# A change to a kernel

A Trainium2 kernel in raw Bass. Each change is traced through the code before it is run; then its result is given, and at the end why.

## The inputs

From the reference program:

~~~python
kernel_name = 'mk_lm_tower_d1_tok_ids256_r4_ae6283'
~~~

The reference program's inputs, by name, type and shape:

~~~text
x: int32 [2, 2048]
L0_tok_shared_embedding: float32 [12504, 64]
L0_tok_hash_weights_table: float32 [25000, 2]
L0_attn_Q: float32 [8, 64, 64]
L0_attn_E: float32 [8, 64, 64]
L0_ffn_ln1_w: float32 [64]
L0_ffn_ln2_w: float32 [64]
L0_ffn_wq: float32 [64, 64]
L0_ffn_wk: float32 [32, 64]
L0_ffn_wv: float32 [32, 64]
L0_ffn_wo: float32 [64, 64]
L0_ffn_router_w: float32 [8, 64]
L0_ffn_w1: float32 [8, 170, 64]
L0_ffn_w2: float32 [8, 64, 170]
L0_ffn_w3: float32 [8, 170, 64]
~~~

## The kernel

This version passes the check below. Parts that the changes do not touch are left out, as marked.

~~~python
from contextlib import ExitStack
import concourse.bass as bass
from concourse import mybir
F32 = mybir.dt.float32
BF16 = mybir.dt.bfloat16
I32 = mybir.dt.int32
U32 = mybir.dt.uint32
ALU = mybir.AluOpType
ACT = mybir.ActivationFunctionType
AX = mybir.AxisListType.X
P = 128
C = 64
NB, T = 2, 2048
BLK = 512
TPB = BLK // P
NBLK = NB * T // BLK
BPS = T // BLK
NT = NB * T // P
LH = 8
NPAIR = LH // 2
NH, NKV, HD = 4, 2, 16
VW = 32
NQK = (NH + NKV) * HD
NTERM = 6
KSC = NTERM * HD
KROWS = KSC + 3
QPART = [0, 0, 1, 1, 0, 2]
KPART = [0, 1, 0, 1, 2, 0]
NE, HID = 8, 170
EW = 32
NHID = NE * HID
NKT = (NHID + P - 1) // P
HASHP, HASHM, IC, NSPECIAL, VOCAB = 100003, 12500, 4, 4, 25000
HASH_A, HASH_B = (12345, 20011), (6789, 54321)
EPS_LN, EPS_RMS = 1e-5, 1e-6
NEG = -1e30
def at(n, k=1, per=1):
    return per * n + k + 1
def wait(eng, s, value):
    if not (isinstance(value, int) and value < 2):
        eng.wait_ge(s, value)
def bcast(ap, n):
    return ap.unsqueeze(len(ap.shape)).to_broadcast([*ap.shape, n])
def program(nc, ids, table, hash_w, lq, le, ln1, ln2, wqk, wrot, wv, wo, wr, w1, w3, w2, sel, cos, sin, out):
    with ExitStack() as ctx:
        def sb(name, shape, dt=F32):
            return ctx.enter_context(nc.sbuf_tensor(name, shape, dt))
        sems = []
        def sem(name, first=1):
            s = ctx.enter_context(nc.semaphore(name))
            if first:
                sems.append(s)
            return s
        ps = ctx.enter_context(nc.psum_tensor("ps", [P, 8, 512], F32))
        bank = [ps[:, i, :] for i in range(8)]
        parts_dram = nc.dram_tensor("qk_parts", (NBLK, NQK, 3, BLK), BF16, kind="Internal").ap()
# ... lines 57 to 63 left out
        Vn = sb("Vn", [P, NT, NKV * VW])
# ... lines 65 to 81 left out
        AB = sb("AB", [P, 2, BLK], BF16)
# ... lines 83 to 98 left out
        def weight3(name, n):
            return sb(name, [P, 3, n], BF16)
# ... lines 101 to 117 left out
        pexp = sb("pexp", [P, 2, NH, BLK])
# ... lines 119 to 130 left out
        WT = rp[:, :, :].bitcast(BF16).rearrange("p a (s t) -> p (a s) t", s=2)
# ... lines 132 to 139 left out
        rows_ok = sem("rows_ok")
        gathered = sem("gathered", first=0)
        emb_used = sem("emb_used")
        var_r = [sem(f"var_r{i}") for i in range(3)]
        xr_ok, x1_ok, split_ok, stacked, ab_ok = ([sem(f"{x}{i}") for i in range(2)] for x in ("xr_ok", "x1_ok", "split_ok", "stacked", "ab_ok"))
        sd_r = [sem(f"sd_r{i}") for i in range(3)]
        rr_ok, sum_ok = sem("rr_ok"), sem("sum_ok")
# ... lines 147 to 158 left out
        out_done = sem("out_done")
        qs_free = sem("qs_free")
        mx_ps, mx_ok, m3_ok, mt_ps, mrow_ok, m_in = sem("mx_ps"), sem("mx_ok"), sem("m3_ok"), sem("mt_ps"), sem("mrow_ok"), sem("m_in")
        st_ps, exp_ok, pv_ok = sem("st_ps"), sem("exp_ok"), sem("pv_ok")
        yT_ps, yT_ok, yn_ps, yn_ok = sem("yT_ps"), sem("yT_ok"), sem("yn_ps"), sem("yn_ok")
        xb_ok, xb1_ok, sb_ok, stb, abb_ok = sem("xb_ok"), sem("xb1_ok"), sem("sb_ok"), sem("stb"), sem("abb_ok")
        wo_ps, wo_ok = sem("wo_ps"), sem("wo_ok")
        var2_ok, sd2_ok = sem("var2_ok"), sem("sd2_ok")
        lg_ps, lg_ok, lm_ok, pe_ok, w_ok = sem("lg_ps"), sem("lg_ok"), sem("lm_ok"), sem("pe_ok"), sem("w_ok")
        WT_ps, WT_ok = sem("WT_ps"), sem("WT_ok")
        gu_ps, wb_ps, sg_ok, hu_ok, hh_ok, w2_done = sem("gu_ps"), sem("wb_ps"), sem("sg_ok"), sem("hu_ok"), sem("hh_ok"), sem("w2_done")
        eT_ok, en_ps, en_ok, fin_ok = sem("eT_ok"), sem("en_ps"), sem("en_ok"), sem("fin_ok")
        block = ctx.enter_context(nc.Block())
        outv = out.rearrange("b (t p) c -> p (b t) c", p=P)
        WEIGHTS = [(lq, lq3, NPAIR * P), (wqk, wqk3[:, :, 0:NQK], NQK), (wrot, wqk3[:, :, NQK:], NQK), (wv, wv3, NKV * HD),
                   (wo, wo3, C), (wr, wr3, NE), (w1, w13, NHID), (w3, w33, NHID)]
        WEIGHTS_A = 4
        STEPS = [(i, s) for i in range(NBLK) for s in range(TPB * (i % BPS + 1))]
        LAST = [max(g for g, (i, _) in enumerate(STEPS) if i == k) for k in range(NBLK)]
        UNITS = [(j, t, h, c) for j in range(NBLK) for t in range(TPB) for h in range(NH) for c in range(j % BPS + 1)]
        U_END = [sum(1 for u in UNITS if u[0] <= j) for j in range(NBLK)]
        def plan_units():
            due = [(LAST[j - 1] - 2, U_END[j]) for j in range(2, NBLK)]
            done, out = U_END[1], []
            for g in range(len(STEPS)):
                ahead = [-(-(u - done) // (d - g)) for d, u in due if d > g]
                n = max([0, *ahead])
                out.append((done, done + n))
                done += n
            return out
        IN_STEP = plan_units()
        EVENTS = [[] for _ in range(len(STEPS) + 8)]
        for j in range(2, NBLK):
            g = next(g for g, (_, u) in enumerate(IN_STEP) if u >= U_END[j])
            EVENTS[g + 1].append(("row", j))
        for i in range(NBLK):
            for d, e in enumerate(("norm", "y_copy", "y_stack", "y_product", "y_sum")):
                EVENTS[LAST[i] + 1 + d].append((e, i))
        ROOT = LAST[BPS - 1] + 6
        EVENTS[ROOT].append(("root", 0))
        EVENTS[ROOT + 1].append(("inverse", 0))
        for i, g in enumerate((2, 5, 10, 13)):
            for d, e in enumerate(("x_norm", "x_copy", "x_stack", "x_product", "x_keep")):
                EVENTS[ROOT + g + d].append((e, i))
        for d, e in ((20, "top_exp"), (21, "top_two")):
            EVENTS[ROOT + d].append((e, 0))
        for i in range(BPS):
            EVENTS[ROOT + 28 + i].append(("turn", i))
        EVENTS[-1] += [("root", 1), ("inverse", 1)]
        EVENTS_C = [[(e, i) for i in range(BPS + 2 * n, BPS + 2 * n + 2) for e in ("x_norm", "x_copy", "x_stack", "x_product", "x_keep")]
                    for n in range(2)]
        EVENTS_C.append([("top_exp", 1), ("top_two", 1)])
        EVENTS_C.append([("turn", i) for i in range(BPS, NBLK)])
        ROUND = {(e[0], i): r for r, (e, i) in enumerate([x for ev in (*EVENTS, *EVENTS_C) for x in ev if x[0] in ("y_copy", "x_copy")])}
        @block.sync
        def _(sp):
            for s in sems:
                sp.sem_inc(s, 1)
            sp.dma_start(xid[:, :], ids).then_inc(consts_in, 16)
            sp.dma_start(leS[:, :, :], le).then_inc(consts_in, 16)
            sp.dma_start(ln1b[:, :], ln1.to_broadcast([P, C])).then_inc(consts_in, 16)
            sp.dma_start(ln2b[:, :], ln2.to_broadcast([P, C])).then_inc(consts_in, 16)
            sp.dma_start(w2S[:, :, :], w2).then_inc(consts_in, 16)
            sp.dma_start(selb[:, :], sel).then_inc(consts_in, 16)
            def load_weights(first, last):
                for i in range(first, last):
                    src, _, n = WEIGHTS[i]
                    wait(sp, weight_free, at(i - 1))
                    sp.dma_start(wtmp[:, 0:n], src).then_inc(weight_in, 16)
            load_weights(0, WEIGHTS_A)
            with sp.Fori(0, NBLK) as n:
                sp.wait_ge(rope_ok, at(n, 0, 2))
                sp.dma_start(csb[:, 0, :], cos[:, bass.ts(n, BLK)]).then_inc(cs_in, 16)
                sp.dma_start(csb[:, 1, :], sin[:, bass.ts(n, BLK)]).then_inc(cs_in, 16)
                sp.wait_ge(parts_ok, at(n))
                sp.dma_start(parts_dram[bass.ts(n, 1), :, :, :].rearrange("a p s t -> (a p) s t"), qkp[:, :, :]).then_inc(parts_out, 16)
                sp.wait_ge(parts_out, at(n, 16, 16))
                for g in range(NTERM):
                    src = parts_dram[bass.ts(n, 1), 0:NH * HD, QPART[g], :].rearrange("a (h d) t -> d (a h) t", d=HD)
                    sp.dma_start(Qs[g * HD:(g + 1) * HD, bass.ts(n, 1), :, :].rearrange("p a h t -> p (a h) t"), src).then_inc(qk_in, 16)
                    src = parts_dram[bass.ts(n, 1), NH * HD:NQK, KPART[g], :].rearrange("a (h d) t -> d (a h) t", d=HD)
                    sp.dma_start(Ks[g * HD:(g + 1) * HD, bass.ts(n, 1), :, :].rearrange("p a h t -> p (a h) t"), src).then_inc(qk_in, 16)
            sp.wait_ge(qk_in, at(NBLK - 1, 12 * 16, 12 * 16))
            load_weights(WEIGHTS_A, len(WEIGHTS))
            with sp.Fori(0, NBLK) as n:
                sp.wait_ge(fin_ok, at(n))
                sp.dma_start(outv[:, bass.ts(n, TPB), :], fin[:, :, :]).then_inc(out_done, 16)
            sp.wait_ge(out_done, at(NBLK - 1, 16, 16))
        @block.gpsimd
        def _(pool):
            nc.gpsimd.memset(ident[:, :], 0.0)
            nc.gpsimd.memset(keep_t_ge_u[:, :], 1.0)
            nc.gpsimd.memset(Vn[:, :, :], 0.0)
            pool.drain()
            nc.gpsimd.memset(Ks[KSC:KROWS, :, :, :], 1.0)
# ... lines 254 to 273 left out
            def gather(n):
                wait(pool, emb_used, at(n, 0))
                for t in range(TPB):
                    for h in range(2):
                        pool.indirect_dma_start(emb[:, t, h, :], None, table,
                                                bass.IndirectOffsetOnAxis(ap=rows[:, n * TPB + t, h:h + 1], axis=0)).then_inc(gathered, 16)
                    pool.indirect_dma_start(embw[:, t, :], None, hash_w,
                                            bass.IndirectOffsetOnAxis(ap=rows[:, n * TPB + t, 2:3], axis=0)).then_inc(gathered, 16)
            def rotated(n):
                pool.wait_ge(rope_ok, at(n, 2, 2))
                wait(pool, parts_out, at(n, 0, 16))
                g.tensor_tensor(rp[:, 0, :], rp[:, 1, :], rp[:, 2, :], ALU.add)
                g.tensor_tensor(qkp[:, 0, :], rp[:, 1, :], rp[:, 2, :], ALU.add).then_inc(sum_ok, 1)
                pool.drain()
                g.tensor_tensor(rp[:, 3, :], rp[:, 0, :], qkp[:, 0, :], ALU.subtract)
                g.tensor_tensor(qkp[:, 1, :], rp[:, 0, :], qkp[:, 0, :], ALU.subtract)
                pool.drain()
                g.tensor_tensor(qkp[:, 2, :], rp[:, 3, :], qkp[:, 1, :], ALU.subtract).then_inc(parts_ok, 1)
# ... lines 292 to 313 left out
        def _(act):
            a = nc.scalar
            def split_copies(n, i, src):
                act.wait_ge(xr_ok[i], at(n))
                if i == 0:
                    wait(act, stacked[0], at(n - 1))
                    wait(act, stacked[1], at(n - 2))
                else:
                    if isinstance(n, int) and n == NBLK - 1:
                        act.wait_ge(stacked[1], at(n - 1))
                    else:
                        act.wait_ge(stacked[0], at(n + 1))
                a.activation(Sx[:, :, 0:C], src, ACT.Copy)
                a.activation(Sx[:, :, 2 * C:3 * C], src, ACT.Copy).then_inc(x1_ok[i], 1)
            def sqrt(n, i):
                act.wait_ge(var_r[i], at(n))
                a.activation(st[:, 2 + i, :], st[:, 2 + i, :], ACT.Sqrt).then_inc(sd_r[i], 1)
            def evac_ab(n, i):
                act.wait_ge(stacked[i], at(n))
                if i == 0:
                    wait(act, v_ps, at(n - 2))
                elif not (isinstance(n, int) and n == NBLK - 1):
                    act.wait_ge(qh_ps, at(n + 1, NPAIR, NPAIR))
                else:
                    act.wait_ge(v_ps, at(n - 1))
                a.activation(AB[:, :, :], bank[0].bitcast(BF16).rearrange("p (s t) -> p s t", s=2), ACT.Copy).then_inc(ab_ok[i], 1)
            def g_copy(n, c):
                act.wait_ge(g_ps, at(n, c + 1, TPB))
                a.activation(Gs[:, :, c * P:(c + 1) * P], bank[6 + c % 2].rearrange("p (a t) -> p a t", a=NPAIR),
                             ACT.Copy).then_inc(g_ok, 1)
            def v_copy(n):
                act.wait_ge(v_ps, at(n))
                act.wait_ge(v_ps, 1)
                a.activation(Vn[:, bass.ts(n, TPB), :].rearrange("p t (g w) -> p t g w", g=NKV)[:, :, :, 0:HD],
                             bank[1][:, 0:TPB * NKV * HD].rearrange("p (t g d) -> p t g d", t=TPB, g=NKV),
                             ACT.Copy).then_inc(v_ok, 1)
# ... lines 350 to 384 left out
            v_copy(NBLK - 1)
            def row(j):
                act.wait_ge(mt_ps, at(j))
                wait(act, m_in, at(j, 0, 48))
                a.activation(mrow[:, :], bank[6].bitcast(BF16)[0:3 * NH * TPB, 0:P], ACT.Copy).then_inc(mrow_ok, 1)
                act.wait_ge(mrow_ok, at(j))
                for g in range(3):
                    act.dma_start(Qs[KSC + g:KSC + g + 1, j, :, :].rearrange("p h (i t) -> p (h i) t", t=P),
                                  mrow[g * NH * TPB:(g + 1) * NH * TPB, :]).then_inc(m_in, 16)
            def norm(i):
                act.wait_ge(pv_ok, at(LAST[i]))
                wait(act, yn_ps, at(i - 1))
                a.activation(yT[:, :], bank[7], ACT.Copy).then_inc(yT_ok, 1)
            def first_split(r, src):
                wait(act, stb, at(r - 1))
                a.activation(Sx[:, :, 0:C], src, ACT.Copy)
                a.activation(Sx[:, :, 2 * C:3 * C], src, ACT.Copy).then_inc(xb1_ok, 1)
            def y_copy(i):
                act.wait_ge(yn_ok, at(i))
                first_split(ROUND["y", i], y_all[:, i * TPB:(i + 1) * TPB, :])
            def x_copy(i):
                act.wait_ge(xb_ok, at(i))
                first_split(ROUND["x", i], hn[:, :, :])
            def stack_copy(r, dst, misc):
                act.wait_ge(stb, at(r))
                a.activation(dst, bank[misc].bitcast(BF16).rearrange("p (s t) -> p s t", s=2), ACT.Copy).then_inc(abb_ok, 1)
            def y_stack(i):
                wait(act, wo_ps, at(i - 1))
                stack_copy(ROUND["y", i], AB[:, :, :], 6)
            def x_stack(i):
                stack_copy(ROUND["x", i], ABf[:, i, :, :], 6 if i < BPS else 7)
            def root(b):
                act.wait_ge(var2_ok, at(b))
                part = var2[:, b * (T // P):(b + 1) * (T // P)]
                a.activation(part, part, ACT.Sqrt).then_inc(sd2_ok, 1)
            def top_exp(b):
                act.wait_ge(lm_ok, at(b))
                part = slice(b * (T // P), (b + 1) * (T // P))
                a.activation(pr[:, part, :], lg[:, part, :], ACT.Exp).then_inc(pe_ok, 1)
            def turn(i):
                act.wait_ge(WT_ps, at(i))
                a.activation(WT[:, i, :], bank[6 if i < BPS else 7].bitcast(BF16)[0:3 * EW, 0:BLK], ACT.Copy).then_inc(WT_ok, 1)
            does = {"row": row, "norm": None, "y_copy": y_copy, "x_copy": x_copy, "y_stack": y_stack, "x_stack": x_stack,
                    "root": root, "top_exp": top_exp, "turn": turn}
            def events(found):
                for e, i in found:
                    if does.get(e):
                        does[e](i)
            row(0)
            row(1)
            act.wait_ge(parts_ok, at(NBLK - 1))
            for g, (i, s) in enumerate(STEPS):
                off = max(0, s - TPB * (i % BPS)) * P
                for hp in range(2):
                    act.wait_ge(st_ps, at(g, hp + 1, 2))
                    wait(act, pv_ok, at(g - 2))
                    a.activation(pexp[:, g % 2, 2 * hp:2 * hp + 2, off:], ps[:, 2 * hp:2 * hp + 2, off:], ACT.Exp,
                                 scale=float(HD) ** -0.5).then_inc(exp_ok, 1)
                events(EVENTS[g])
                if g == LAST[i]:
                    norm(i)
            for found in EVENTS[len(STEPS):]:
                events(found)
            def finish_copy(n):
                act.wait_ge(w2_done, at(n, NKT, NKT))
                wait(act, en_ps, at(n - 1))
                a.activation(yT[:, :], bank[6], ACT.Copy).then_inc(eT_ok, 1)
            def experts(n, q, found=()):
                for j in range(NKT):
                    m = min(P, NHID - j * P)
                    slot = (q + j) % 2
                    act.wait_ge(gu_ps, at(n, j + 1, NKT))
                    wait(act, hu_ok, at(n, j - 1, NKT))
                    a.activation(sg[0:m, slot, :], bank[slot][0:m, :], ACT.Silu).then_inc(sg_ok, 1)
                    if j == 0 and not (isinstance(n, int) and n == 0):
                        finish_copy(n - 1)
                    events(found[2 * j:2 * j + 2])
                events(found[2 * NKT:])
            experts(0, 0, EVENTS_C[0])
            experts(1, 1, EVENTS_C[1])
            experts(2, 0, EVENTS_C[2])
            experts(3, 1, EVENTS_C[3])
            with act.Fori(2, NBLK // 2) as p:
                experts(2 * p, 0)
# ... lines 469 to 471 left out
        def _(dve):
# ... lines 473 to 479 left out
            for s in range(1, NB + 1):
                v.memset(keep[:, s * BPS - 1:s * BPS], 0.0)
            dve.wait_ge(consts_in, at(0, 96, 16))
            v.tensor_scalar(dig[:, 0, :], xid[:, :], 63, None, ALU.bitwise_and)
            v.tensor_scalar(dig[:, 1, :], xid[:, :], 6, 63, ALU.logical_shift_right, ALU.bitwise_and)
            v.tensor_scalar(dig[:, 2, :], xid[:, :], 12, None, ALU.logical_shift_right)
            dve.drain()
            def reduce_mod(m):
# ... lines 488 to 535 left out
            def mean_square(n, i, x, eps):
                v.tensor_tensor(sq[:, :, :], x, x, ALU.mult)
                dve.drain()
                v.tensor_reduce(st[:, 1, :], sq[:, :, :], AX, ALU.add)
                dve.drain()
                v.tensor_scalar(st[:, 2 + i, :], st[:, 1, :], 1.0 / C, eps, ALU.mult, ALU.add).then_inc(var_r[i], 1)
            def inverse(n, i):
                dve.wait_ge(sd_r[i], at(n))
                v.reciprocal(st[:, 2 + i, :], st[:, 2 + i, :])
                dve.drain()
            def center(dst, x):
                v.tensor_reduce(st[:, 0, :], x, AX, ALU.add)
                dve.drain()
                v.tensor_scalar(st[:, 0, :], st[:, 0, :], -1.0 / C, None, ALU.mult)
                dve.drain()
                v.tensor_tensor(dst, x, bcast(st[:, 0, :], C), ALU.add)
                dve.drain()
            def split_rest(n, i, x):
                dve.wait_ge(x1_ok[i], at(n))
                v.tensor_tensor(res[:, :, :], x, Sx[:, :, 0:C], ALU.subtract)
                v.tensor_tensor(Sx[:, :, C:2 * C], x, Sx[:, :, 0:C], ALU.subtract)
                dve.drain()
                v.tensor_tensor(Sx[:, :, 3 * C:4 * C], res[:, :, :], Sx[:, :, C:2 * C], ALU.subtract).then_inc(split_ok[i], 1)
                dve.drain()
            def block_of(x, n):
                return x[:, bass.ds(n * TPB, TPB), :]
            def prep_embed(n):
                h0 = block_of(h_all, n)
                dve.wait_ge(gathered, 16 * 3 * TPB * (n + 1))
                v.tensor_tensor(t2[:, :, :, :], emb[:, :, :, :], bcast(embw[:, :, :], C), ALU.mult).then_inc(emb_used, 1)
                dve.drain()
                v.tensor_tensor(h0, t2[:, :, 0, :], t2[:, :, 1, :], ALU.add)
                dve.drain()
                center(xp, h0)
                mean_square(n, 0, xp, EPS_LN)
            def prep_norm(n):
                inverse(n, 0)
                v.tensor_tensor(rn[:, :, :], xp, bcast(st[:, 2, :], C), ALU.mult).then_inc(xr_ok[0], 1)
                dve.drain()
                split_rest(n, 0, rn[:, :, :])
            def post_add(n):
                h = block_of(h_all, n).rearrange("p (s m) d -> p m s d", s=2)
                dve.wait_ge(on_ps, at(n))
                v.tensor_tensor(h, h, bank[5][:, 0:2 * P].rearrange("p (m s d) -> p m s d", m=2, s=2), ALU.add).then_inc(on_ok, 1)
                dve.drain()
            def post_center(n):
                center(xc[:, :, :], block_of(h_all, n))
                mean_square(n, 1, xc[:, :, :], EPS_LN)
            def post_norm(n):
                inverse(n, 1)
                v.tensor_tensor(block_of(x_all, n), xc[:, :, :], bcast(st[:, 3, :], C), ALU.mult)
                dve.drain()
                mean_square(n, 2, block_of(x_all, n), EPS_RMS)
            def post_split(n):
                inverse(n, 2)
                v.tensor_tensor(xc[:, :, :], block_of(x_all, n), bcast(st[:, 4, :], C), ALU.mult)
                dve.drain()
                v.tensor_tensor(hn[:, :, :], xc[:, :, :], ln1b[:, :].unsqueeze(1).to_broadcast([P, TPB, C]), ALU.mult).then_inc(xr_ok[1], 1)
                dve.drain()
                split_rest(n, 1, hn[:, :, :])
            def post_rotate(n):
                dve.wait_ge(qk_ps, at(n))
                dve.wait_ge(cs_in, at(n, 32, 32))
                wait(dve, sum_ok, at(n, 0))
                v.tensor_tensor(rp[:, 1, :], bank[2][0:NQK, :], csb[:, 0, :], ALU.mult).then_inc(rope_ok, 1)
                v.tensor_tensor(rp[:, 2, :], bank[3][0:NQK, :], csb[:, 1, :], ALU.mult).then_inc(rope_ok, 1)
            def omega_mask(n, c):
                for e in range(2):
                    dve.wait_ge(om_ps, at(n, 2 * c + e + 1, 2 * TPB))
                    wait(dve, g_ps, at(n, c, TPB))
                    v.tensor_tensor(om[:, e, :, :], bank[4 + e].rearrange("p (a t) -> p a t", a=NPAIR),
                                    keep_t_ge_u[:, :].unsqueeze(1).to_broadcast([P, NPAIR, P]), ALU.mult).then_inc(om_ok, 1)
            def double_r(n):
                wait(dve, g_ps, at(n, 0, TPB))
                v.tensor_copy(rr[:, :, 0:C], rn[:, :, :]).then_inc(rr_ok, 1)
                v.tensor_copy(rr[:, :, C:2 * C], rn[:, :, :]).then_inc(rr_ok, 1)
# ... lines 612 to 656 left out
            post_norm(NBLK - 1)
            def maxima(first, last):
                for u in range(first, last):
                    j, t, h, c = UNITS[u]
                    k = j % BPS
                    w = BLK if c < k else (t + 1) * P
                    dve.wait_ge(mx_ps, at(u))
                    v.tensor_reduce(mxc[:, h, t, c:c + 1], bank[4 + u % 2][:, 0:w], AX, ALU.max).then_inc(mx_ok, 1)
                    if u + 1 < U_END[j]:
                        continue
                    dve.drain()
                    if k:
                        v.tensor_reduce(mneg[:, 0, :], mxc[:, :, :, 0:k + 1].rearrange("p h i c -> p (h i) c"), AX, ALU.max, negate=True)
                    else:
                        v.tensor_scalar(mneg[:, 0, :], mxc[:, :, :, 0].rearrange("p h i -> p (h i)"), -1.0, None, ALU.mult)
                    dve.drain()
                    wait(dve, mt_ps, at(j - 1))
                    v.tensor_copy(m3[:, 0, :], mneg[:, 0, :])
                    dve.drain()
                    v.tensor_tensor(mneg[:, 1, :], mneg[:, 0, :], m3[:, 0, :], ALU.subtract)
                    v.tensor_tensor(m3[:, 1, :], mneg[:, 0, :], m3[:, 0, :], ALU.subtract)
                    dve.drain()
                    v.tensor_tensor(m3[:, 2, :], mneg[:, 1, :], m3[:, 1, :], ALU.subtract).then_inc(m3_ok, 1)
                    dve.drain()
# ... lines 681 to 684 left out
            maxima(U_END[0], U_END[1])
            def norm(i):
                dve.wait_ge(yn_ps, at(i))
                yn = bank[6].rearrange("p (t h w) -> p t h w", t=TPB, h=NH)
                v.reciprocal(rden[:, :, :], yn[:, :, :, HD])
                dve.drain()
                v.tensor_tensor(y_all[:, i * TPB:(i + 1) * TPB, :].rearrange("p t (h d) -> p t h d", h=NH),
                                yn[:, :, :, 0:HD], bcast(rden[:, :, :], HD), ALU.mult).then_inc(yn_ok, 1)
                dve.drain()
            def later_splits(r, x):
                dve.wait_ge(xb1_ok, at(r))
                v.tensor_tensor(res[:, :, :], x, Sx[:, :, 0:C], ALU.subtract)
                v.tensor_tensor(Sx[:, :, C:2 * C], x, Sx[:, :, 0:C], ALU.subtract)
                dve.drain()
                v.tensor_tensor(Sx[:, :, 3 * C:4 * C], res[:, :, :], Sx[:, :, C:2 * C], ALU.subtract).then_inc(sb_ok, 1)
                dve.drain()
            def y_copy(i):
                later_splits(ROUND["y", i], y_all[:, i * TPB:(i + 1) * TPB, :])
            def x_copy(i):
                later_splits(ROUND["x", i], hn[:, :, :])
            def y_sum(i):
                x = x_all[:, i * TPB:(i + 1) * TPB, :]
                dve.wait_ge(wo_ps, at(i))
                v.tensor_tensor(x, x, bank[6][:, 0:TPB * C].rearrange("p (t c) -> p t c", t=TPB), ALU.add).then_inc(wo_ok, 1)
                dve.drain()
                v.tensor_tensor(sq[:, :, :], x, x, ALU.mult)
                dve.drain()
                v.tensor_reduce(var2[:, i * TPB:(i + 1) * TPB], sq[:, :, :], AX, ALU.add)
                dve.drain()
            def root(b):
                part = var2[:, b * (T // P):(b + 1) * (T // P)]
                v.tensor_scalar(part, part, 1.0 / C, EPS_RMS, ALU.mult, ALU.add).then_inc(var2_ok, 1)
            def inverse_root(b):
                part = var2[:, b * (T // P):(b + 1) * (T // P)]
                dve.wait_ge(sd2_ok, at(b))
                v.reciprocal(part, part)
                dve.drain()
            def x_norm(i):
                v.tensor_tensor(xc[:, :, :], x_all[:, i * TPB:(i + 1) * TPB, :], bcast(var2[:, i * TPB:(i + 1) * TPB], C), ALU.mult)
                dve.drain()
                v.tensor_tensor(hn[:, :, :], xc[:, :, :], ln2b[:, :].unsqueeze(1).to_broadcast([P, TPB, C]), ALU.mult).then_inc(xb_ok, 1)
                dve.drain()
            def x_keep(i):
                dve.wait_ge(lg_ps, at(i))
                v.tensor_copy(lg[:, i * TPB:(i + 1) * TPB, :],
                              bank[6 if i < BPS else 7][:, 0:TPB * NE].rearrange("p (t c) -> p t c", t=TPB)).then_inc(lg_ok, 1)
                dve.drain()
            def top_exp(b):
                part = slice(b * (T // P), (b + 1) * (T // P))
                v.tensor_reduce(cols[:, 0, part], lg[:, part, :], AX, ALU.max)
                dve.drain()
                v.tensor_tensor(lg[:, part, :], lg[:, part, :], bcast(cols[:, 0, part], NE), ALU.subtract).then_inc(lm_ok, 1)
                dve.drain()
            def top_two(b):
                part = slice(b * (T // P), (b + 1) * (T // P))
                rk = rank[:, :].unsqueeze(1).to_broadcast([P, T // P, NE])
# ... lines 741 to 748 left out
                for i in range(2):
                    v.tensor_reduce(c_[1 + i], p_, AX, ALU.max)
                    dve.drain()
                    v.tensor_tensor(t_, p_, bcast(c_[1 + i], NE), ALU.is_equal)
                    dve.drain()
                    v.tensor_tensor(t_, t_, rk, ALU.mult)
                    dve.drain()
                    v.tensor_reduce(c_[0], t_, AX, ALU.max)
                    dve.drain()
                    v.tensor_tensor(t_, t_, bcast(c_[0], NE), ALU.is_equal)
                    dve.drain()
                    if i == 0:
                        v.tensor_tensor(w_, t_, p_, ALU.mult)
                        dve.drain()
                        v.scalar_tensor_tensor(p_, t_, -2.0, p_, ALU.mult, ALU.add)
                        dve.drain()
                    else:
                        v.tensor_tensor(t_, t_, p_, ALU.mult)
                        dve.drain()
                        v.tensor_tensor(w_, t_, w_, ALU.add)
                        v.scalar_tensor_tensor(c_[0], c_[1], 1e-9, c_[2], ALU.add, ALU.add)
                        dve.drain()
                v.reciprocal(c_[3], c_[0])
                dve.drain()
                v.tensor_tensor(w_, w_, bcast(c_[3], NE), ALU.mult)
                dve.drain()
                v.tensor_copy(w3s[:, part, 0, 0:NE], w_)
                dve.drain()
                v.tensor_tensor(t_, w_, w3s[:, part, 0, 0:NE], ALU.subtract)
                v.tensor_tensor(w3s[:, part, 1, 0:NE], w_, w3s[:, part, 0, 0:NE], ALU.subtract)
                dve.drain()
                v.tensor_tensor(w3s[:, part, 2, 0:NE], t_, w3s[:, part, 1, 0:NE], ALU.subtract).then_inc(w_ok, 1)
                dve.drain()
            does = {"norm": norm, "y_copy": y_copy, "x_copy": x_copy, "y_sum": y_sum, "root": root, "inverse": inverse_root,
                    "x_norm": x_norm, "x_keep": x_keep, "top_exp": top_exp, "top_two": top_two}
            def events(found):
                for e, i in found:
                    if does.get(e):
                        does[e](i)
            for g in range(len(STEPS)):
                maxima(*IN_STEP[g])
                events(EVENTS[g])
            for found in EVENTS[len(STEPS):]:
                events(found)
            def finish(n):
                dve.wait_ge(en_ps, at(n))
                en = bank[7].rearrange("p (t s c) -> p t s c", t=TPB, s=2)
                v.tensor_tensor(xc[:, :, :], block_of(x_all, n), en[:, :, 0, :], ALU.add)
                dve.drain()
                v.tensor_tensor(sq[:, :, :], xc[:, :, :], en[:, :, 1, :], ALU.add).then_inc(en_ok, 1)
                dve.drain()
                wait(dve, out_done, at(n, 0, 16))
                v.tensor_tensor(fin[:, :, :], sq[:, :, :], block_of(h_all, n), ALU.add).then_inc(fin_ok, 1)
                dve.drain()
            def experts(n, q, found=()):
                for j in range(NKT):
                    m = min(P, NHID - j * P)
                    slot = (q + j) % 2
                    dve.wait_ge(sg_ok, at(n, j + 1, NKT))
                    v.tensor_tensor(hu[0:m, slot, :], sg[0:m, slot, :], bank[2 + slot][0:m, :], ALU.mult).then_inc(hu_ok, 1)
                    dve.drain()
                    dve.wait_ge(wb_ps, at(n, j + 1, NKT))
                    wait(dve, w2_done, at(n, j - 1, NKT))
                    v.tensor_tensor(hh[0:m, slot, :], hu[0:m, slot, :], bank[4 + slot][0:m, :], ALU.mult).then_inc(hh_ok, 1)
                    if j == 3 and not (isinstance(n, int) and n == 0):
                        finish(n - 1)
                    events(found[2 * j:2 * j + 2])
                events(found[2 * NKT:])
            experts(0, 0, EVENTS_C[0])
            experts(1, 1, EVENTS_C[1])
            experts(2, 0, EVENTS_C[2])
            experts(3, 1, EVENTS_C[3])
            with dve.Fori(2, NBLK // 2) as p:
                experts(2 * p, 0)
# ... lines 823 to 825 left out
        def _(pe):
            mm = nc.tensor.matmul
            def stack_transposes(n, i):
                pe.wait_ge(split_ok[i], at(n))
                if i == 0:
                    wait(pe, ab_ok[1], at(n - 2))
                elif isinstance(n, int) and n == NBLK - 1:
                    pe.wait_ge(ab_ok[1], at(n - 1))
                else:
                    pe.wait_ge(ab_ok[0], at(n + 1))
                dst = bank[0].bitcast(BF16).rearrange("p (s t) -> p s t", s=2)
                for t in range(TPB):
                    for s in range(2):
                        last = nc.tensor.transpose(dst[:, s, t * P:(t + 1) * P], Sx[:, t, s * P:(s + 1) * P], identb[:, :])
                last.then_inc(stacked[i], 1)
            def split3(dst, w, cols, x):
                for k in range(3):
                    last = mm(dst, w[:, k, cols], AB[:, k // 2, x], start=(k == 0), stop=(k == 2))
                return last
            def omega(n, c):
                for e, rT in enumerate((rTe, rTo)):
                    wait(pe, om_ok, at(n, 2 * (c - 1) + e + 1, 2 * TPB))
                    mm(bank[4 + e], rT[:, c * P:(c + 1) * P], qh[:, :, c * P:(c + 1) * P], start=True, stop=True).then_inc(om_ps, 1)
            def qk_products(n):
                pe.wait_ge(ab_ok[1], at(n))
                split3(bank[2][0:NQK, :], wqk3, slice(0, NQK), slice(0, BLK))
                split3(bank[3][0:NQK, :], wqk3, slice(NQK, 2 * NQK), slice(0, BLK)).then_inc(qk_ps, 1)
            def v_products(n):
                for t in range(TPB):
                    for k in range(3):
                        last = mm(bank[1][:, t * NKV * HD:(t + 1) * NKV * HD], AB[:, k // 2, t * P:(t + 1) * P], wv3[:, k, :],
                                  start=(k == 0), stop=(k == 2))
                last.then_inc(v_ps, 1)
            def main(n, post):
# ... lines 860 to 867 left out
                for p in range(NPAIR):
                    if p >= 2:
                        pe.wait_ge(qh_ok, at(n, p - 1, NPAIR))
                    split3(bank[2 + p % 2], lq3, slice(p * P, (p + 1) * P), slice(0, BLK)).then_inc(qh_ps, 1)
                pe.wait_ge(rT_ok, at(n))
                for c in range(TPB):
# ... lines 874 to 879 left out
                for c in range(TPB):
                    wait(pe, g_ok, at(n, c - 1, TPB))
                    mm(bank[6 + c % 2], Cd[:, c, :], qh[:, :, c * P:(c + 1) * P], start=True, stop=False).then_inc(inter_done, 1)
                    if c + 1 < TPB:
                        omega(n, c + 1)
# ... lines 885 to 909 left out
            with pe.Fori(1, NBLK) as n:
                main(n, True)
            def max_units(first, last):
                for u in range(first, last):
                    j, t, h, c = UNITS[u]
                    k = j % BPS
                    w = BLK if c < k else (t + 1) * P
                    pe.wait_ge(qk_in, at(j, 12 * 16, 12 * 16))
                    wait(pe, mx_ok, at(u - 2))
                    dst = bank[4 + u % 2]
                    last_mm = mm(dst[:, 0:w], Qs[0:KSC, j, h, t * P:(t + 1) * P], Ks[0:KSC, j - k + c, h // 2, 0:w], start=True, stop=(c < k))
                    if c == k:
                        last_mm = mm(dst[:, t * P:(t + 1) * P], identb[:, :], neg_t_lt_s[:, :], start=False, stop=True)
                    last_mm.then_inc(mx_ps, 1)
            reader = {}
            def take(b):
                if b in reader:
                    pe.wait_ge(*reader[b])
            def row(j):
                pe.wait_ge(m3_ok, at(j))
                take(6)
                nc.tensor.transpose(bank[6].bitcast(BF16)[0:3 * NH * TPB, 0:P], m3[:, :, :].rearrange("p g c -> p (g c)"),
                                    identb[:, :]).then_inc(mt_ps, 1)
                reader[6] = (mrow_ok, at(j))
            def score(g, hp):
                i, s = STEPS[g]
                d = s - TPB * (i % BPS)
                off = max(0, d) * P
                wait(pe, exp_ok, at(g - 1, hp + 1, 2))
                if s == 0 and hp == 0:
                    pe.wait_ge(m_in, at(i, 48, 48))
                for h in (2 * hp, 2 * hp + 1):
                    last = mm(ps[:, h, off:], Ks[:, i - i % BPS + s // TPB, hp, s % TPB * P:(s % TPB + 1) * P],
                              Qs[:, i, h, off:], start=True, stop=(d < 0))
                    if d >= 0:
                        last = mm(ps[:, h, off:off + P], identb[:, :], neg_s_gt_t[:, :], start=False, stop=True)
                last.then_inc(st_ps, 1)
            def weigh(g):
                i, s = STEPS[g]
                off = max(0, s - TPB * (i % BPS)) * P
                pe.wait_ge(exp_ok, at(g, 2, 2))
                if s == 0:
                    wait(pe, yT_ok, at(i - 1))
                for h in range(NH):
                    last = mm(bank[7][h * VW:(h + 1) * VW, off:], Vn[:, i // BPS * (T // P) + s, h // 2 * VW:(h // 2 + 1) * VW],
                              pexp[:, g % 2, h, off:], start=(s == 0), stop=(g == LAST[i]))
                last.then_inc(pv_ok, 1)
            def norm(i):
                pe.wait_ge(yT_ok, at(i))
                take(6)
                for t in range(TPB):
                    last = nc.tensor.transpose(bank[6][:, t * P:(t + 1) * P], yT[:, t * P:(t + 1) * P], ident[:, :])
                last.then_inc(yn_ps, 1)
                reader[6] = (yn_ok, at(i))
            def stack(r, b):
                pe.wait_ge(sb_ok, at(r))
                take(b)
                dst = bank[b].bitcast(BF16).rearrange("p (s t) -> p s t", s=2)
                for t in range(TPB):
                    for s in range(2):
                        last = nc.tensor.transpose(dst[:, s, t * P:(t + 1) * P], Sx[:, t, s * P:(s + 1) * P], identb[:, :])
                last.then_inc(stb, 1)
                reader[b] = (abb_ok, at(r))
            def y_stack(i):
                stack(ROUND["y", i], 6)
            def x_stack(i):
                stack(ROUND["x", i], 6 if i < BPS else 7)
            def y_product(i):
                pe.wait_ge(late_ok, at(0, 1))
                pe.wait_ge(abb_ok, at(ROUND["y", i]))
                take(6)
                for t in range(TPB):
                    for k in range(3):
                        last = mm(bank[6][:, t * C:(t + 1) * C], AB[:, k // 2, t * P:(t + 1) * P], wo3[:, k, :], start=(k == 0), stop=(k == 2))
                last.then_inc(wo_ps, 1)
                reader[6] = (wo_ok, at(i))
            def x_product(i):
                b = 6 if i < BPS else 7
                pe.wait_ge(late_ok, at(0, 2))
                pe.wait_ge(abb_ok, at(ROUND["x", i]))
                take(b)
                for t in range(TPB):
                    for k in range(3):
                        last = mm(bank[b][:, t * NE:(t + 1) * NE], ABf[:, i, k // 2, t * P:(t + 1) * P], wr3[:, k, :], start=(k == 0), stop=(k == 2))
                last.then_inc(lg_ps, 1)
                reader[b] = (lg_ok, at(i))
            def turn(i):
                b = 6 if i < BPS else 7
                pe.wait_ge(w_ok, at(i // BPS))
                take(b)
                for t in range(TPB):
                    last = nc.tensor.transpose(bank[b].bitcast(BF16)[0:3 * EW, t * P:(t + 1) * P],
                                               w3s[:, i * TPB + t, :, :].rearrange("p g e -> p (g e)"), identb[:, :])
                last.then_inc(WT_ps, 1)
                reader[b] = (WT_ok, at(i))
            does = {"row": row, "norm": norm, "y_stack": y_stack, "y_product": y_product, "x_stack": x_stack,
                    "x_product": x_product, "turn": turn}
            def events(found):
                for e, i in found:
                    if does.get(e):
                        does[e](i)
            pe.wait_ge(on_ok, at(NBLK - 1))
            max_units(0, U_END[0])
            stack_transposes(NBLK - 1, 1)
            row(0)
            qk_products(NBLK - 1)
            v_products(NBLK - 1)
            max_units(U_END[0], U_END[1])
            row(1)
            pe.wait_ge(rope_ok, at(NBLK - 1, 2, 2))
            pe.wait_ge(v_ok, at(NBLK - 1))
            for g in range(len(STEPS)):
                first, last = IN_STEP[g]
                half = (first + last) // 2
                score(g, 0)
                max_units(first, half)
                score(g, 1)
                if g:
                    weigh(g - 1)
                max_units(half, last)
                events(EVENTS[g])
            weigh(len(STEPS) - 1)
            for found in EVENTS[len(STEPS):]:
                events(found)
            pe.wait_ge(late_ok, at(0, 4))
            reader[7] = (yT_ok, at(NBLK - 1))
            pe.wait_ge(exp_ok, at(len(STEPS) - 1, 2, 2))
            pe.wait_ge(wo_ok, at(NBLK - 1))
            pe.wait_ge(WT_ok, at(BPS - 1))
            def gates(n, j, q):
                m = min(P, NHID - j * P)
                slot = (q + j) % 2
                wait(pe, hu_ok, at(n, j - 1, NKT))
                for dst, w in ((bank[slot], w13), (bank[2 + slot], w33)):
                    for i in range(3):
                        last = mm(dst[0:m, :], w[:, i, j * P:j * P + m], ABf[:, bass.ds(n, 1), i // 2, :].rearrange("p a t -> p (a t)"),
                                  start=(i == 0), stop=(i == 2))
                last.then_inc(gu_ps, 1)
                wait(pe, hh_ok, at(n, j - 1, NKT))
                mm(bank[4 + slot][0:m, :], selb[:, j * P:j * P + m], WT[:, bass.ds(n, 1), :].rearrange("p a t -> p (a t)"),
                   start=True, stop=True).then_inc(wb_ps, 1)
            def down(n, j, q):
                m = min(P, NHID - j * P)
                pe.wait_ge(hh_ok, at(n, j + 1, NKT))
                if j == 0:
                    wait(pe, eT_ok, at(n - 1))
                mm(bank[6][j % 2 * C:(j % 2 + 1) * C, :], w2S[0:m, j, :], hh[0:m, (q + j) % 2, :],
                   start=(j < 2), stop=(j >= NKT - 2)).then_inc(w2_done, 1)
            def finish(n):
                pe.wait_ge(eT_ok, at(n))
                if isinstance(n, int):
                    take(7)
                else:
                    pe.wait_ge(en_ok, at(n - 1))
                for t in range(TPB):
                    last = nc.tensor.transpose(bank[7][:, t * P:(t + 1) * P], yT[:, t * P:(t + 1) * P], ident[:, :])
                last.then_inc(en_ps, 1)
                reader[7] = (en_ok, at(n))
            def experts(n, q, found=()):
                for j in range(NKT):
                    gates(n, j, q)
                    if j:
                        down(n, j - 1, q)
                    elif not (isinstance(n, int) and n == 0):
                        down(n - 1, NKT - 1, 1 - q)
                    if j == 2 and not (isinstance(n, int) and n == 0):
                        finish(n - 1)
                    events(found[2 * j:2 * j + 2])
                events(found[2 * NKT:])
# ... lines 1079 to 1087 left out
def rope_tables():
    import numpy as np
    inv_freq = 1.0 / 10000.0 ** (np.arange(0, HD, 2, dtype=np.float32) / HD)
    freqs = np.outer(np.arange(T, dtype=np.float32), inv_freq)
    emb = np.concatenate([freqs, freqs], axis=-1)
    cos, sin = np.cos(emb).astype(np.float32), np.sin(emb).astype(np.float32)
    sin = np.concatenate([-sin[:, :HD // 2], sin[:, HD // 2:]], axis=-1)
    return [np.ascontiguousarray(np.tile(x.T, (NH + NKV, NB))) for x in (cos, sin)]
def kernel(x, L0_tok_shared_embedding, L0_tok_hash_weights_table, L0_attn_Q, L0_attn_E, L0_ffn_ln1_w, L0_ffn_ln2_w,
# ... lines 1097 to 1101 left out
    def twice(w):
        return np.concatenate([w, w], axis=0)
# ... lines 1104 to 1108 left out
    arrays = {
# ... lines 1110 to 1124 left out
        "sel": np.tile(np.arange(NKT * P)[None, :] // HID == np.arange(EW)[:, None], (3, 1)).astype(ml_dtypes.bfloat16),
# ... lines 1126 to 1130 left out
    args = [nc.dram_tensor(k, a.shape, mybir.dt.from_np(a.dtype), kind="ExternalInput").ap() for k, a in arrays.items()]
    out = nc.dram_tensor("out", (NB, T, C), F32, kind="ExternalOutput").ap()
# ... lines 1133 to 1136 left out
~~~

## The check

Each version is built for the chip and then run in the instruction-level simulator with its race detector on. The run must end, and the outputs must be finite and agree with the reference within bounds. A version can fail by a data race, a semaphore race, a deadlock, NaN or inf, wrong values, a read of memory that it has not written, or a refusal by the build. The simulator fills memory that was never written with NaN and refuses most reads of bytes that still belong to an earlier tile.

## Change 1, to the kernel above

~~~diff
--- before.py
+++ after.py
@@ -177,39 +177,48 @@
         LAST = [max(g for g, (i, _) in enumerate(STEPS) if i == k) for k in range(NBLK)]
         UNITS = [(j, t, h, c) for j in range(NBLK) for t in range(TPB) for h in range(NH) for c in range(j % BPS + 1)]
         U_END = [sum(1 for u in UNITS if u[0] <= j) for j in range(NBLK)]
+        def step_cost(g):
+            i, s = STEPS[g]
+            return (NH * 2 + 1) * (BLK - max(0, s - TPB * (i % BPS)) * P)
         def plan_units():
             due = [(LAST[j - 1] - 2, U_END[j]) for j in range(2, NBLK)]
             done, out = U_END[1], []
             for g in range(len(STEPS)):
-                ahead = [-(-(u - done) // (d - g)) for d, u in due if d > g]
-                n = max([0, *ahead])
+                ahead = [(u - done) * step_cost(g) / sum(map(step_cost, range(g, d))) for d, u in due if d > g]
+                n = int(max([0, *ahead]) + 0.999)
                 out.append((done, done + n))
                 done += n
             return out
         IN_STEP = plan_units()
-        EVENTS = [[] for _ in range(len(STEPS) + 8)]
+        FLUSH = 12
+        X_AT = (10, 13, 16, 19)
+        EVENTS = {e: [[] for _ in range(len(STEPS) + FLUSH)] for e in ("pe", "act", "dve")}
+        def put(chain, i, g):
+            for d, engine, name in chain:
+                EVENTS[engine][g + d].append((name, i))
+        Y_CHAIN = [(1, "act", "norm"), (2, "pe", "norm"), (3, "dve", "norm"), (3, "act", "y_copy"), (5, "dve", "y_copy"),
+                   (5, "pe", "y_stack"), (6, "act", "y_stack"), (7, "pe", "y_product"), (8, "dve", "y_sum")]
+        X_CHAIN = [(0, "dve", "x_norm"), (0, "act", "x_copy"), (2, "dve", "x_copy"), (2, "pe", "x_stack"), (3, "act", "x_stack"),
+                   (4, "pe", "x_product"), (5, "dve", "x_keep")]
         for j in range(2, NBLK):
             g = next(g for g, (_, u) in enumerate(IN_STEP) if u >= U_END[j])
-            EVENTS[g + 1].append(("row", j))
+            put([(1, "pe", "row"), (1, "act", "row")], j, g)
         for i in range(NBLK):
-            for d, e in enumerate(("norm", "y_copy", "y_stack", "y_product", "y_sum")):
-                EVENTS[LAST[i] + 1 + d].append((e, i))
-        ROOT = LAST[BPS - 1] + 6
-        EVENTS[ROOT].append(("root", 0))
-        EVENTS[ROOT + 1].append(("inverse", 0))
-        for i, g in enumerate((2, 5, 10, 13)):
-            for d, e in enumerate(("x_norm", "x_copy", "x_stack", "x_product", "x_keep")):
-                EVENTS[ROOT + g + d].append((e, i))
-        for d, e in ((20, "top_exp"), (21, "top_two")):
-            EVENTS[ROOT + d].append((e, 0))
+            put(Y_CHAIN, i, LAST[i])
+        ROOT = LAST[BPS - 1] + 8
+        ROOTS = [(0, "dve", "root"), (0, "act", "root"), (1, "dve", "inverse")]
+        put(ROOTS, 0, ROOT)
+        for i, g in enumerate(X_AT):
+            put(X_CHAIN, i, LAST[BPS - 1] + g)
+        put([(0, "dve", "top_exp"), (1, "act", "top_exp"), (2, "dve", "top_two")], 0, LAST[BPS - 1] + X_AT[-1] + 6)
         for i in range(BPS):
-            EVENTS[ROOT + 28 + i].append(("turn", i))
-        EVENTS[-1] += [("root", 1), ("inverse", 1)]
+            put([(0, "pe", "turn"), (1, "act", "turn")], i, LAST[BPS - 1] + X_AT[-1] + 10 + i)
+        put(ROOTS, 1, len(STEPS) + FLUSH - 2)
         EVENTS_C = [[(e, i) for i in range(BPS + 2 * n, BPS + 2 * n + 2) for e in ("x_norm", "x_copy", "x_stack", "x_product", "x_keep")]
                     for n in range(2)]
         EVENTS_C.append([("top_exp", 1), ("top_two", 1)])
         EVENTS_C.append([("turn", i) for i in range(BPS, NBLK)])
-        ROUND = {(e[0], i): r for r, (e, i) in enumerate([x for ev in (*EVENTS, *EVENTS_C) for x in ev if x[0] in ("y_copy", "x_copy")])}
+        ROUND = {(e[0], i): r for r, (e, i) in enumerate([x for ev in (*EVENTS["act"], *EVENTS_C) for x in ev if x[0] in ("y_copy", "x_copy")])}
         @block.sync
         def _(sp):
             for s in sems:
@@ -424,7 +433,7 @@
             def turn(i):
                 act.wait_ge(WT_ps, at(i))
                 a.activation(WT[:, i, :], bank[6 if i < BPS else 7].bitcast(BF16)[0:3 * EW, 0:BLK], ACT.Copy).then_inc(WT_ok, 1)
-            does = {"row": row, "norm": None, "y_copy": y_copy, "x_copy": x_copy, "y_stack": y_stack, "x_stack": x_stack,
+            does = {"row": row, "norm": norm, "y_copy": y_copy, "x_copy": x_copy, "y_stack": y_stack, "x_stack": x_stack,
                     "root": root, "top_exp": top_exp, "turn": turn}
             def events(found):
                 for e, i in found:
@@ -440,10 +449,8 @@
                     wait(act, pv_ok, at(g - 2))
                     a.activation(pexp[:, g % 2, 2 * hp:2 * hp + 2, off:], ps[:, 2 * hp:2 * hp + 2, off:], ACT.Exp,
                                  scale=float(HD) ** -0.5).then_inc(exp_ok, 1)
-                events(EVENTS[g])
-                if g == LAST[i]:
-                    norm(i)
-            for found in EVENTS[len(STEPS):]:
+                events(EVENTS["act"][g])
+            for found in EVENTS["act"][len(STEPS):]:
                 events(found)
             def finish_copy(n):
                 act.wait_ge(w2_done, at(n, NKT, NKT))
@@ -785,10 +792,12 @@
                 for e, i in found:
                     if does.get(e):
                         does[e](i)
-            for g in range(len(STEPS)):
-                maxima(*IN_STEP[g])
-                events(EVENTS[g])
-            for found in EVENTS[len(STEPS):]:
+            for g, (first, last) in enumerate(IN_STEP):
+                half = (first + last) // 2
+                maxima(first, half)
+                events(EVENTS["dve"][g])
+                maxima(half, last)
+            for found in EVENTS["dve"][len(STEPS):]:
                 events(found)
             def finish(n):
                 dve.wait_ge(en_ps, at(n))
@@ -944,16 +953,19 @@
                     if d >= 0:
                         last = mm(ps[:, h, off:off + P], identb[:, :], neg_s_gt_t[:, :], start=False, stop=True)
                 last.then_inc(st_ps, 1)
-            def weigh(g):
+            def weigh(g, part):
                 i, s = STEPS[g]
                 off = max(0, s - TPB * (i % BPS)) * P
-                pe.wait_ge(exp_ok, at(g, 2, 2))
-                if s == 0:
-                    wait(pe, yT_ok, at(i - 1))
-                for h in range(NH):
-                    last = mm(bank[7][h * VW:(h + 1) * VW, off:], Vn[:, i // BPS * (T // P) + s, h // 2 * VW:(h // 2 + 1) * VW],
-                              pexp[:, g % 2, h, off:], start=(s == 0), stop=(g == LAST[i]))
-                last.then_inc(pv_ok, 1)
+                lo, hi = max(off, part * (BLK // 2)), (part + 1) * (BLK // 2) if s else (1 - part) * BLK
+                if part == 0:
+                    pe.wait_ge(exp_ok, at(g, 2, 2))
+                    if s == 0:
+                        wait(pe, yT_ok, at(i - 1))
+                for h in range(NH if lo < hi else 0):
+                    last = mm(bank[7][h * VW:(h + 1) * VW, lo:hi], Vn[:, i // BPS * (T // P) + s, h // 2 * VW:(h // 2 + 1) * VW],
+                              pexp[:, g % 2, h, lo:hi], start=(s == 0), stop=(g == LAST[i]))
+                if part == (1 if s else 0):
+                    last.then_inc(pv_ok, 1)
             def norm(i):
                 pe.wait_ge(yT_ok, at(i))
                 take(6)
@@ -1020,16 +1032,21 @@
             pe.wait_ge(v_ok, at(NBLK - 1))
             for g in range(len(STEPS)):
                 first, last = IN_STEP[g]
-                half = (first + last) // 2
+                stand = [first + (last - first) * k // 4 for k in range(5)]
                 score(g, 0)
-                max_units(first, half)
+                max_units(stand[0], stand[1])
                 score(g, 1)
+                max_units(stand[1], stand[2])
                 if g:
-                    weigh(g - 1)
-                max_units(half, last)
-                events(EVENTS[g])
-            weigh(len(STEPS) - 1)
-            for found in EVENTS[len(STEPS):]:
+                    weigh(g - 1, 0)
+                max_units(stand[2], stand[3])
+                if g:
+                    weigh(g - 1, 1)
+                max_units(stand[3], stand[4])
+                events(EVENTS["pe"][g])
+            weigh(len(STEPS) - 1, 0)
+            weigh(len(STEPS) - 1, 1)
+            for found in EVENTS["pe"][len(STEPS):]:
                 events(found)
             pe.wait_ge(late_ok, at(0, 4))
             reader[7] = (yT_ok, at(NBLK - 1))
~~~

### Trace

1. Hunks in order.
 - `step_cost` and `plan_units`: the split of max units over steps (banks 4/5, `mx_ps`, `mx_ok`), and so the index of each "row" event.
 - `EVENTS` becomes one list per engine with separate offsets. This touches `Y_CHAIN`, `X_CHAIN`, rows, `ROOTS`, turns, bank 6, Sx, AB, ABf and `yn_ok`/`abb_ok`/`wo_ok`/`lg_ok`/`stb`.
 - `ROUND` is built from the act list.
 - act: `norm` moves into the events.
 - dve: events sit between two halves of `maxima`.
 - pe: `weigh(g, part)` by column halves of bank 7, with `pv_ok`.
 - pe main loop: max units in quarters.

2. Constants. STEPS has 4, 8, 12, 16, 4, 8, 12, 16 steps, 80 in all. LAST = 3, 11, 23, 39, 43, 51, 63, 79. U_END = 16, 48, 96, 160, 176, 208, 256, 320. Due pairs are (9,96), (21,160), (37,176), (41,208), (49,256), (61,320). The lists have 92 entries. The latest are y_sum(7) at 87 and the second root/inverse at 90 and 91, so no index overflows.

3. `plan_units`, in costs of 128 columns (the factor 9 cancels): steps 0..3 cost 4,3,2,1; steps 4..8 cost 4 each; 9,10,11 cost 3,2,1; 12..20 cost 4 each. Sums from 0 are 30 to d=9 and 72 to d=21.
 - g=0: 48*4/30=6.4, n=7, done 55.
 - g=1: 41*3/26=4.73, n=5, done 60.
 - g=2: 36*2/23=3.13, n=int(4.129)=4, done 64.
 - g=3: 32/21=1.52, n=2, done 66.
 - g=4: due 9 gives 30*4/20=6, due 21 gives 94*4/62=6.06, n=7, done 73.
 - g=5: due 21 gives 87*4/58=6, done 79.
 - g=6: 81*4/54=6, done 85.
 - g=7: 75*4/50=6, done 91.
 - g=8: 69*4/46=6, done 97.

 The later dues ask less (for 61 at g=4: 254*4/198=5.13). The first g with u>=96 is 8, so `put([(1, "pe", "row"), (1, "act", "row")], j, g)` places row(2) at index 9 on both engines. At g=d-1 the quotient is exactly u-done, so no deadline is missed.

4. Does `weigh` in halves keep its counts? For s=0, part 0 has lo=0, hi=512 and increments `pv_ok`; part 1 has lo=256, hi=0 and issues nothing. For s>0, part 0 covers off..256 (empty once off>=256), part 1 covers max(off,256)..512 and increments. There is one increment per g. The `start` matmuls stay full width, one head per 32-partition quadrant. The Trainium skill's PSUM page clears bits over bank × written quadrant, so heads do not clear each other. The exp wait in part 0 precedes both parts on the in-order queue. This place is sound.

5. act `norm(i)` at LAST+1 waits `pv_ok` at LAST[i], given by `weigh` in PE step LAST+1. For i=0 that is step 4, before PE events 4. `weigh` of step 4 runs in PE step 5 and waits `yT_ok` from act events 4. No cycle lies there.

6. Is the round order equal on all engines? act copies: y0 6, y1 14, y2 26, y3 42, y4 46, x0 49, x1 52, y5 54, x2 55, x3 58, y6 66, y7 82. dve copies: 8, 16, 28, 44, 48, 51, 54, 56, 57, 60, 68, 84. The PE stacks have the same indices as dve. The order agrees, so the Sx rounds count consistently.

7. Bank 6 near step 9. PE index 5: norm(0), reader `yn_ok`, given by dve at 6. PE index 8: y_stack(0) takes that and sets `reader[b] = (abb_ok, at(r))` with r=0, value 2. `abb_ok` starts at 1, so one act `stack_copy` is needed. On act, y_stack(0) has offset 6: index 3+6=9.

8. PE index 9 holds row(2). It waits `pe.wait_ge(m3_ok, at(j))`: unit 95 is in step 8, and dve reaches it in `maxima(half, last)` of step 8, so that passes. Then `take(6)` waits `abb_ok` >= 2, before the transpose that increments `mt_ps`.

9. What order has act in index 9? The loop `for j in range(2, NBLK)` that puts the rows runs before `put(Y_CHAIN, i, LAST[i])`, so the list is row(2), then y_stack(0). act row(2) begins `act.wait_ge(mt_ps, at(j))`, value 4; after rows 0 and 1 the semaphore holds 3. Only PE's row(2) raises it. PE's row(2) waits for `abb_ok`, which only act's y_stack(0), behind this wait on the same queue, raises. Does an earlier act copy raise it? The first round is y0, and `stack_copy` is the only printed place with `abb_ok`. The cycle closes: PE row(2) → act y_stack(0) → act row(2) → PE row(2).

10. Did the earlier form avoid this? Its y_stack was at LAST[0]+3=6 on both engines, well before row(2). The new +5/+6 spacing makes the reader meet the row.

11. Later places, briefly. PE index 53 holds norm(5) (51+2), then x_product(0) (39+10+4), both on bank 6. `take(6)` in x_product waits `yn_ok` for 5, given by dve norm(5) at 54. dve first runs `maxima(first, half)` of step 54. From g=21 the deadline at 61 asks for 4 to 5 units per full step, so the half is not empty and its `mx_ps` lies behind PE's events 53. This is a second cycle. Index 56 has y_stack(5), then x_product(1), waiting for act's y_stack(5) at 57, whose exp needs PE score(57): a third.

12. Other new reads: var2 is inverted at 48 before x_norm(0) at 49; hn is rewritten at 52, after dve x_copy(0) at 51. act x_copy(2) at 55 waits for `stb` of y5 at PE 56, and PE 56's scores need only the exps of 55. These orders hold. The aliasing of ABf is left out and is not needed here.

13. Weighing. Nothing before index 9 shows a race or wrong data. The cycle of steps 8 and 9 depends on list order and semaphore counts only, so it holds on every schedule and is met first; the cycles at 53 and 56 lie behind it. The forecast is that PE and act stop at event 9 with dve and the output DMA starved behind them.

Verdict before the run: it deadlocks (chance of passing: 3 in 100).

### Result

The version deadlocked.

~~~text
DeadlockException: Deadlock detected!
simulate(): machine quiescent with 28 timeline(s) still parked — deadlock:
  core 0 I-2658: parked on SemWait { wait: SyncWait { sync_type: semaphore, id: 153, ant_name: Some("mx_ps"), wait_mode: sem_ge_imm, wait_value: Some(104), wait_reg: None }, receive_overhead_ns: 7 }
  core 0 I-4853: parked on SemWait { wait: SyncWait { sync_type: semaphore, id: 170, ant_name: Some("abb_ok"), wait_mode: sem_ge_imm, wait_value: Some(2), wait_reg: None }, receive_overhead_ns: 29 }
[cut]
~~~

## Trying a fix

Step 9 found it. The PE line is parked on `abb_ok` 2, inside row(2)'s `take(6)`; act's y_stack(0) stands behind its own row(2). The dve line, `mx_ps` 104, is unit 102, first of step 10. The rest is cut. Stacks must precede rows on act, rows precede stacks on PE.

~~~diff
--- before.py
+++ after.py
@@ -192,5 +192,5 @@
         IN_STEP = plan_units()
         FLUSH = 12
-        X_AT = (10, 13, 16, 19)
+        X_AT = (11, 14, 18, 21)
         EVENTS = {e: [[] for _ in range(len(STEPS) + FLUSH)] for e in ("pe", "act", "dve")}
         def put(chain, i, g):
@@ -201,9 +201,11 @@
         X_CHAIN = [(0, "dve", "x_norm"), (0, "act", "x_copy"), (2, "dve", "x_copy"), (2, "pe", "x_stack"), (3, "act", "x_stack"),
                    (4, "pe", "x_product"), (5, "dve", "x_keep")]
-        for j in range(2, NBLK):
-            g = next(g for g, (_, u) in enumerate(IN_STEP) if u >= U_END[j])
-            put([(1, "pe", "row"), (1, "act", "row")], j, g)
+        ROW_AT = [next(g for g, (_, u) in enumerate(IN_STEP) if u >= U_END[j]) for j in range(2, NBLK)]
+        for j, g in enumerate(ROW_AT, 2):
+            put([(1, "pe", "row")], j, g)
         for i in range(NBLK):
             put(Y_CHAIN, i, LAST[i])
+        for j, g in enumerate(ROW_AT, 2):
+            put([(1, "act", "row")], j, g)
         ROOT = LAST[BPS - 1] + 8
         ROOTS = [(0, "dve", "root"), (0, "act", "root"), (1, "dve", "inverse")]
@@ -213,5 +215,5 @@
         put([(0, "dve", "top_exp"), (1, "act", "top_exp"), (2, "dve", "top_two")], 0, LAST[BPS - 1] + X_AT[-1] + 6)
         for i in range(BPS):
-            put([(0, "pe", "turn"), (1, "act", "turn")], i, LAST[BPS - 1] + X_AT[-1] + 10 + i)
+            put([(0, "pe", "turn"), (1, "act", "turn")], i, LAST[BPS - 1] + X_AT[-1] + 11 + i)
         put(ROOTS, 1, len(STEPS) + FLUSH - 2)
         EVENTS_C = [[(e, i) for i in range(BPS + 2 * n, BPS + 2 * n + 2) for e in ("x_norm", "x_copy", "x_stack", "x_product", "x_keep")]
~~~

Rows fall at 9, 21, 26, 32, 44 and 61. At 44 and 61 PE's row goes first and act answers at that index. The x stacks and products move to 52 to 64, clear of norm(5), y_stack(5) and y_product(5). Turns move to 71 to 74, because the old 68 and 70 met y_stack(6) and y_product(6). The risk is act's y_copy(5) at 54, which waits for PE's x_stack(1) at 55, and aliasing in left-out lines. Chance of passing: 80 in 100.

The patched version passed the check.

The pass confirms that the reordered lists and moved offsets end and agree with the reference, though the patched version was not run on a chip. The patch cures the fault and keeps the per-engine lists. It gives up some earliness: the x chains start one to two steps later and the turns three. No run tested the moves of `X_AT` and the turns alone. `put` still checks no collision: index 9 on act and index 44 on PE rest on list order. Index 61 does not: with `x_product` (2) first, `row` (7) would wait for dve's `x_keep` (2) at 62, and dve has no maxima left from step 61 on. The reason given for leaving index 70 was wrong too: `turn` (2) behind `y_product` (6) closes no cycle there, because dve reaches `y_sum` (6) at 71 without any further work from PE.

## Why change 1 failed

The rule is from the code: an in-order queue cannot pass a wait whose increment needs work queued behind that wait. In the passing kernel PE and act ran their events from one shared list, and `y_stack` (0) stood at index 6 on both, before `row` (2), so act had freed bank 6 by then. A chip would hang too: the Trainium skill's page on debugging hangs names an unsatisfiable set of semaphore waits as a usual cause.

The trace in hindsight. The forecast of a deadlock was right, and by the real cause. Steps 8 and 9 decided it, and both hold.

The one list of the passing kernel also gave PE and act the same order at each index.

The further cycles in step 11, at indices 53 and 56, recount correctly from the code, but no run reached them. The same recount gives two more that the step does not list. At 61 PE's `row` (7) waits for act's `x_stack` (3), which stands behind act's own `row` (7), as at index 9. At 68 `turn` (0) waits for act's `y_stack` (6) at 69, whose exp needs PE's `score` of step 69. The patched version moves all four apart, and its pass does not show what each move alone was worth. Step 12 leaves the aliasing of ABf open; the pass shows no fault from it in the patched version, where `x_stack` (0) on act is one step later.

To carry over. When one shared event list is split into per-engine lists with separate offsets, check at each index with two users of a bank, and at each index where one engine both frees the bank and serves its next user, that the step freeing the bank is not queued behind a wait on the second user, or on work that stands behind that user in its own queue.
